# A change to a kernel

A Trainium2 kernel in raw Bass for eight cores. Each change is traced through the code before it is run; then its result is given, and at the end why.

## The inputs

From the reference program:

~~~python
kernel_name = 'mk_seq_preln_d1_jaxref_2048_c3ff24'
def setup_inputs(seed: int = 0):
    np.random.seed(seed)
    _w = jnp.asarray
    def _L0_attn_setup():
        import jax, jax.numpy as jnp
        import numpy as np
        EPS = 1e-06
        N_HEADS = 16
        D_NOPE = 128
        D_ROPE = 64
        def rmsnorm(x, g):
            xf = x.astype(jnp.float32)
            n = xf * jax.lax.rsqrt(jnp.mean(xf * xf, axis=-1, keepdims=True) + EPS)
            return n.astype(x.dtype) * g
        def rope(x):
            S, D = (x.shape[-2], x.shape[-1])
            freqs = 1.0 / 10000.0 ** (jnp.arange(0, D, 2, dtype=jnp.float32) / D)
            ang = jnp.arange(S, dtype=jnp.float32)[:, None] * freqs
            ang = jnp.repeat(ang, 2, axis=-1)
            cos, sin = (jnp.cos(ang), jnp.sin(ang))
            x2 = x.reshape(*x.shape[:-1], D // 2, 2)
            xr = jnp.stack([-x2[..., 1], x2[..., 0]], axis=-1).reshape(x.shape)
            return x * cos + xr * sin
        key = jax.random.key(seed)
        ks = jax.random.split(key, 9)
        def w(k, shape):
            return jax.random.normal(k, shape, dtype=jnp.float32) * shape[0] ** (-0.5)
        return {'x': jax.random.normal(ks[0], (2, 2048, 2048), dtype=jnp.float32), 'w_dq': w(ks[1], (2048, 512)), 'g_q': jnp.ones((512,), dtype=jnp.float32), 'w_uq': w(ks[2], (512, 3072)), 'w_dkv': w(ks[3], (2048, 512)), 'g_kv': jnp.ones((512,), dtype=jnp.float32), 'w_ukrope': w(ks[4], (2048, 64)), 'w_uv': w(ks[5], (512, 2048)), 'w_uknope': w(ks[6], (512, 2048)), 'w_o': w(ks[7], (2048, 2048))}
    _L0_attn_in = _L0_attn_setup()
    def _L0_ffn_setup():
        import jax, jax.numpy as jnp
        import numpy as np
        EPS = 1e-08
        def _quantize(w):
            gamma = jnp.mean(jnp.abs(w))
            return jnp.clip(jnp.round(w / (gamma + EPS)), -1.0, 1.0)
        def _bitlinear(x, w):
            return jnp.matmul(x, _quantize(w).T)
        key = jax.random.key(seed)
        k1, k2, k3, k4 = jax.random.split(key, 4)
        d, h = (2048, 5632)
        x = jax.random.normal(k1, (4, 2048, d), dtype=jnp.float32)
        w1 = jax.random.normal(k2, (h, d), dtype=jnp.float32)
        w2 = jax.random.normal(k3, (h, d), dtype=jnp.float32)
        w3 = jax.random.normal(k4, (d, h), dtype=jnp.float32)
        return {'x': x, 'w1': w1, 'w2': w2, 'w3': w3}
    _L0_ffn_in = _L0_ffn_setup()
    _d = {
        "L0_attn_x": _L0_attn_in["x"],
        "L0_attn_w_dq": _L0_attn_in["w_dq"],
        "L0_attn_g_q": _L0_attn_in["g_q"],
        "L0_attn_w_uq": _L0_attn_in["w_uq"],
        "L0_attn_w_dkv": _L0_attn_in["w_dkv"],
        "L0_attn_g_kv": _L0_attn_in["g_kv"],
        "L0_attn_w_ukrope": _L0_attn_in["w_ukrope"],
        "L0_attn_w_uv": _L0_attn_in["w_uv"],
        "L0_attn_w_uknope": _L0_attn_in["w_uknope"],
        "L0_attn_w_o": _L0_attn_in["w_o"],
        "L0_ffn_w1": _L0_ffn_in["w1"],
        "L0_ffn_w2": _L0_ffn_in["w2"],
        "L0_ffn_w3": _L0_ffn_in["w3"],
    }
    _x0 = _d["L0_attn_x"]
    _d["L0_attn_x"] = jax.random.normal(jax.random.fold_in(jax.random.key(seed), 1), (8, 2048, 2048), dtype=_x0.dtype)
    del _x0
    return _d
~~~

## The kernel

This version passes the check below. Parts that the changes do not touch are left out, as marked.

~~~python
from contextlib import ExitStack
import numpy as np
import ml_dtypes
import concourse.bass as bass
import concourse.mybir as mybir
from concourse.bass_utils import run_bass_kernel_spmd
F32 = mybir.dt.float32
BF16 = mybir.dt.bfloat16
AF = mybir.ActivationFunctionType
OP = mybir.AluOpType
AX = mybir.AxisListType
S, D, H, DN, DR, DQ, DKV, HD = 2048, 2048, 16, 128, 64, 512, 512, 5632
NT, KC, HC = S // 128, D // 128, HD // 128
NEG_MASK = -30000.0
QSCALE = float(1.0 / np.sqrt(np.float64(192.0)))
N_CORES = 8
NS = 8 * H
PW = 17 * 128
VW = 130
LW = 1088
TILES = [t for i in range(8) for t in (i, 15 - i)]
CHUNKS = [(m, r, h) for m in range(3) for r in range(HC) for h in range(2)]
ABS_LAT = 2
ABS_OUT = 4
_CACHE = {}
def _chunk_schedule():
    c = 0
    lat, att, out = {}, {}, {}
    for t in range(NT):
        lat[t] = list(range(c, c + ABS_LAT))
        c += ABS_LAT
    for s in range(NS):
        h, i = divmod(s, 8)
        if h < 15 and i in (1, 2, 3, 5, 6, 7):
            att[s] = [c]
            c += 1
    for n in range(14):
        out[n] = list(range(c, c + ABS_OUT))
        c += ABS_OUT
    return lat, att, out, c
LAT_ABS, ATT_ABS, OUT_ABS, N_EARLY = _chunk_schedule()
def _ffn_chunks():
    out, c = {}, N_EARLY
    for i in range(88):
        n = 2 if i % 5 == 4 else 1
        out[i] = [x for x in range(c, c + n) if x < len(CHUNKS)]
        c += n
    return out
FFN_ABS = _ffn_chunks()
def _b_slot(h, i):
    if h >= 15:
        return None
    if i in (0, 2):
        if h >= 12:
            return None
        return ("r", h // 4 + 1, 2 * (h % 4) + i // 2)
    j = {1: 0, 4: 1, 5: 2, 6: 3}.get(i)
    return None if j is None else ("v", h + 1, j)
def _a_slot(h, i):
    if h >= 15:
        return None
    return ("q" if i % 2 == 0 else "k", h + 1, i // 2)
def _slot_counts():
# ... lines 64 to 69 left out
    for s in range(NS):
        h, i = divmod(s, 8)
        if _a_slot(h, i):
            act[_a_slot(h, i)] = len(act) + 1
# ... lines 74 to 76 left out
SA, SD = _slot_counts()
def _rope_index(key):
    return 8 * key[1] + key[2]
def build():
    nc = bass.Bass("TRN2", target_bir_lowering=False,
                   dynamic_dma_scratch_size=8192)
    x_hbm = nc.dram_tensor("x", [S, D], F32, kind="ExternalInput")
    wlat_hbm = nc.dram_tensor("w_lat", [128, KC * LW], F32,
                              kind="ExternalInput")
    gq_hbm = nc.dram_tensor("g_q", [128, DQ], F32, kind="ExternalInput")
    gkv_hbm = nc.dram_tensor("g_kv", [128, DKV], F32, kind="ExternalInput")
    wh_hbm = nc.dram_tensor("w_head", [H, 128, 4 * 384], F32,
                            kind="ExternalInput")
    wr_hbm = nc.dram_tensor("w_rope", [4, 128, 4 * 256], F32,
                            kind="ExternalInput")
    wo_hbm = nc.dram_tensor("w_o", [D, D], F32, kind="ExternalInput")
    w_hbm = [nc.dram_tensor(n, [HD, D], F32, kind="ExternalInput")
             for n in ("w1_p", "w2_p", "w3_p")]
    idn_hbm = nc.dram_tensor("idn", [128, 128], BF16, kind="ExternalInput")
    mask_hbm = nc.dram_tensor("maskd", [128, 128], BF16, kind="ExternalInput")
    qc_hbm = nc.dram_tensor("q_c", [128, S], F32, kind="ExternalInput")
    qs_hbm = nc.dram_tensor("q_s", [128, S], F32, kind="ExternalInput")
    kc_hbm = nc.dram_tensor("k_c", [128, NT * 32], F32, kind="ExternalInput")
    ks_hbm = nc.dram_tensor("k_s", [128, NT * 32], F32, kind="ExternalInput")
    y_hbm = nc.dram_tensor("y", [S, D], F32, kind="ExternalOutput")
    xnew_hbm = nc.dram_tensor("x_new", [S, D], F32, kind="Internal")
    gsum_hbm = nc.dram_tensor("gsum", [128], F32, kind="Internal")
    wt_hbm = [nc.dram_tensor(n, [HC, 128, D], BF16, kind="Internal")
              for n in ("w1qT", "w2qT", "w3qT")]
    def sem(name):
        return nc.alloc_semaphore(name=name)
    place = [nc.sbuf_base + (-nc.sbuf_base) % 32]
    def sb(name, cols, dt, at=None):
        size = cols * (4 if dt == F32 else 2)
        if at is None:
            at = place[0]
            place[0] = at + size + (-size) % 32
        t = nc.alloc_sbuf_tensor_at(name, [128, cols], dt, offset=at)
        return t, at
# ... lines 116 to 122 left out
    idn_sb, _ = sb("idn_sb", 128, BF16)
# ... lines 124 to 127 left out
    L, _ = sb("L", 9 * 2048, BF16)
    cos_sb, cos_at = sb("cos_sb", 2048, F32)
    sin_sb, sin_at = sb("sin_sb", 2048, F32)
# ... lines 131 to 155 left out
    P = [P0, P1, P2]
    PT = [sb(f"PT{i}", PW, BF16)[0] for i in range(3)]
    assert place[0] <= nc.sbuf_usable_end, place[0]
    wlat, _ = sb("wlat", KC * LW, BF16, at=bb_at)
    at = bb_at + KC * LW * 2
    xT = [sb(f"xT{i}", 2048, BF16, at=at + 4096 * i)[0] for i in range(3)]
    at += 3 * 4096
    lt = [sb(f"lt{i}", 2048, BF16, at=at + 4096 * i)[0] for i in range(2)]
    at += 2 * 4096
    tok = [sb(f"tok{i}", 1152, BF16, at=at + 2304 * i)[0] for i in range(3)]
    assert at + 3 * 2304 <= bb_at + NT * 4096
    xs = [sb(f"xs{i}", 2048, F32, at=p_at + 8192 * i)[0] for i in range(3)]
    ktc, _ = sb("ktc", 512, F32, at=hd_at[2])
# ... lines 169 to 172 left out
    wo_at = ([cos_at, cos_at + 4096, sin_at, sin_at + 4096]
             + eo_at[0:2]
             + [L_at for L_at in range(main_at, main_at + 8 * 4096, 4096)]
             + eo_at[2:4])
    wo = [sb(f"wo{k}", 2048, BF16, at=wo_at[k])[0] for k in range(KC)]
    xo = [sb(f"xo{i}", 2048, F32, at=hd_at[i])[0] for i in range(4)]
    ot = [sb(f"ot{i}", 2048, BF16, at=wh_at + 4096 * i)[0] for i in range(3)]
    lo = [sb("lo0", 2048, BF16, at=p2_at)[0], sb("lo1", 2048, BF16, at=p_at)[0]]
    ps = nc.alloc_psum_tensor("ps", [128, 4096], F32)
    PP, PO = 6 * 512, 7 * 512
    s_c, s_i = sem("const"), sem("init")
    with nc.Block("init") as blk:
        @blk.sync
        def _(e):
            e.dma_start(idn_sb[:, :], idn_hbm.ap()).then_inc(s_c, 16)
            e.dma_start(mask_sb[:, :], mask_hbm.ap()).then_inc(s_c, 16)
            e.dma_start(ktc[:, :], kc_hbm.ap()).then_inc(s_c, 16)
            e.dma_start(kts[:, :], ks_hbm.ap()).then_inc(s_c, 16)
            e.dma_start(gq_sb[:, :], gq_hbm.ap()).then_inc(s_c, 16)
            e.dma_start(gkv_sb[:, :], gkv_hbm.ap()).then_inc(s_c, 16)
            e.wait_ge(s_c, 96)
        @blk.vector
        def _(e):
            e.memset(onesr[:, :], 1.0)
            e.memset(cst[:, 0:1], 1e-5)
            e.memset(cst[:, 1:2], 1e-6)
            for i in range(2):
                e.memset(vv[i][:, :], 1.0)
    s_x = [sem(f"x{i}") for i in range(3)]
    s_xT = [sem(f"xT{i}") for i in range(3)]
    s_L = [sem(f"L{i}") for i in range(4)]
    s_wl = [sem(f"wl{i}") for i in range(4)]
    s_wh = [sem(f"wh{i}") for i in range(2)]
    s_wr = [sem(f"wr{i}") for i in range(2)]
    s_cs = sem("cossin")
    s_bn, s_sd, s_nm = sem("bn"), sem("sd"), sem("nm")
    s_lat, s_rs, s_tok = sem("lat"), sem("rs"), sem("tok")
    s_g = [sem(f"g{i}") for i in range(2)]
    s_ga = sem("ga")
    s_sa, s_sd2 = sem("slot_act"), sem("slot_dve")
    s_ea, s_ed, s_rp = sem("evac_act"), sem("evac_dve"), sem("rope")
    s_qr = sem("qr")
    s_sA, s_sB, s_sC = sem("scA"), sem("scB"), sem("scC")
    s_mn, s_mC = sem("maxAB"), sem("maxC")
    s_eA, s_eB, s_eC = sem("expA"), sem("expB"), sem("expC")
    s_pt = [sem(f"pt{i}") for i in range(3)]
    s_pv, s_oe = sem("pv"), sem("oe")
    s_wo = sem("wo")
# ... lines 221 to 226 left out
    def chunk_src(c):
        m, r, hf = CHUNKS[c]
        return w_hbm[m].ap()[r * 128:(r + 1) * 128,
                             hf * 1024:(hf + 1) * 1024]
    with nc.Block("main") as blk:
        @blk.sync
        def _(e):
            def xload(t):
                if t >= 3:
                    e.wait_ge(s_nm, t - 2)
                e.dma_start(xs[t % 3][:, :],
                            x_hbm.ap()[t * 128:(t + 1) * 128, :]
                            ).then_inc(s_x[t % 3], 16)
            def gload(c):
                if c >= 2:
                    e.wait_ge(s_ga, c - 1)
                e.dma_start(gb[c % 2][:, :], chunk_src(c)
                            ).then_inc(s_g[c % 2], 16)
            def ltrans(t):
                e.wait_ge(s_tok, t + 1)
                if t >= 4:
                    e.wait_ge(s_L[t % 4], 16 * (t // 4))
                e.dma_start_transpose(
                    L[:, :].rearrange("p (a b) -> p a b", b=2048)
                    [:, :, t * 128:(t + 1) * 128],
                    tok[t % 3][:, :]).then_inc(s_L[t % 4], 16)
            for t in range(3):
                xload(t)
            e.dma_start(cos_sb[:, :], qc_hbm.ap()).then_inc(s_cs, 16)
            e.dma_start(sin_sb[:, :], qs_hbm.ap()).then_inc(s_cs, 16)
            for c in LAT_ABS[0]:
                gload(c)
            for t in range(NT):
                e.wait_ge(s_nm, t + 1)
                if t >= 3:
                    e.wait_ge(s_lat, t - 2)
                e.dma_start_transpose(
                    xT[t % 3][:, :].rearrange("p (a b) -> p a b", b=128),
                    lt[t % 2][:, :]).then_inc(s_xT[t % 3], 16)
                if t + 3 < NT:
                    xload(t + 3)
                if t >= 2:
                    ltrans(t - 2)
                if t + 1 < NT:
                    for c in LAT_ABS[t + 1]:
                        gload(c)
            ltrans(NT - 2)
            ltrans(NT - 1)
            for c in ATT_ABS.get(0, []) + ATT_ABS.get(1, []):
                gload(c)
            def otrans(n):
                t = TILES[n]
                e.wait_ge(s_oe, 121 + n // 2)
                if n >= 3:
                    e.wait_ge(s_wp, 4 * (n - 2))
                e.dma_start_transpose(
                    ot[n % 3][:, :].rearrange("p (a b) -> p a b", b=128),
                    BB[:, t * 2048:(t + 1) * 2048]
                ).then_inc(s_ot[n % 3], 16)
            def xoload(n):
                t = TILES[n]
                if n >= 4:
                    e.wait_ge(s_xw[n % 4], 16 * (n // 4))
                e.dma_start(xo[n % 4][:, :],
                            x_hbm.ap()[t * 128:(t + 1) * 128, :]
                            ).then_inc(s_xo[n % 4], 16)
            for s in range(NS):
# ... lines 294 to 299 left out
                for c in ATT_ABS.get(s + 2, []):
                    gload(c)
                if s == 122:
                    e.wait_ge(s_sC, 120)
# ... lines 304 to 306 left out
                if s == 123:
                    e.wait_ge(s_sa, SA[("k", 15, 3)])
                    e.wait_ge(s_sd2, SD[("v", 15, 3)])
                if s >= 123 and s <= 125:
                    otrans(s - 123)
            xoload(2)
            e.wait_ge(s_pv, 128)
            xoload(3)
            for c in OUT_ABS[0][0:2]:
                gload(c)
            out_c = [c for n in range(14) for c in OUT_ABS[n]][2:]
            for n in range(NT):
                if n + 3 < NT:
                    otrans(n + 3)
                for c in out_c[4 * n:4 * n + 4]:
                    gload(c)
                t = TILES[n]
                e.wait_ge(s_ad, 4 * (n + 1))
                e.dma_start(xnew_hbm.ap()[t * 128:(t + 1) * 128, :],
                            xo[n % 4][:, :]).then_inc(s_xw[n % 4], 16)
                if n >= 1 and n + 3 < NT:
                    xoload(n + 3)
                e.wait_ge(s_on, n + 1)
                e.dma_start_transpose(
                    BB[:, t * 2048:(t + 1) * 2048]
                    .rearrange("p (a b) -> p a b", b=128),
                    lo[n % 2][:, :]).then_inc(s_bb[n % 2], 16)
            for i in range(4):
                e.wait_ge(s_xw[i], 64)
            for i in range(2):
                e.wait_ge(s_bb[i], 128)
        @blk.gpsimd
        def _(e):
            for q in range(4):
                e.dma_start(wlat[:, q * 4 * LW:(q + 1) * 4 * LW],
                            wlat_hbm.ap()[:, q * 4 * LW:(q + 1) * 4 * LW]
                            ).then_inc(s_wl[q], 16)
            def wrload(g):
                e.dma_start(wr[g % 2][:, :], wr_hbm.ap()[g, :, :]
                            ).then_inc(s_wr[g % 2], 16)
            def whload(h):
                e.dma_start(wh[h % 2][:, :], wh_hbm.ap()[h, :, :]
                            ).then_inc(s_wh[h % 2], 16)
            wrload(0)
            whload(0)
            wrload(1)
            whload(1)
            def rope(key):
                g, m = key[1], key[2]
                c = slice(m * 256, (m + 1) * 256)
                ropes[0] += 1
                if ropes[1]:
                    e.wait_ge(s_qr, ropes[1])
                e.wait_ge(s_ed, SD[key])
                e.tensor_tensor(epr[g % 2][:, c], rt[0][:, 0:256],
                                rt[1][:, 256:512], op=OP.subtract)
                e.tensor_tensor(opr[g % 2][:, c], rt[0][:, 256:512],
                                rt[1][:, 0:256], op=OP.add
                                ).then_inc(s_rp, 1)
            ropes = [0, 0]
            def qassemble(h):
                g, hl = divmod(h, 4)
                r = slice(32 * hl, 32 * hl + 32)
                ropes[1] = 4 * h + 4
                e.wait_ge(s_rp, ropes[0])
                if h >= 2:
                    e.wait_ge(s_sC, 8 * (h - 1))
                for n, (d, src) in enumerate(((0, epr), (32, opr),
                                              (64, epr), (96, opr))):
                    e.wait_ge(s_qr, 4 * h + n)
                    e.tensor_copy(qr[h % 2][d:d + 32, :], src[g % 2][r, :]
                                  ).then_inc(s_qr, 1)
            def woload(k):
                e.dma_start(wo[k][:, :],
                            wo_hbm.ap()[k * 128:(k + 1) * 128, :]
                            ).then_inc(s_wo, 16)
            for m in range(8):
                rope(("r", 0, m))
            qassemble(0)
            for h in range(H):
                if h + 2 < H:
                    e.wait_ge(s_sa, SA[("k", h, 3)])
                    e.wait_ge(s_sd2, SD[("v", h, 3)])
                    whload(h + 2)
                if h in (0, 4):
                    e.wait_ge(s_sd2, SD[("r", h // 4, 7)])
                    wrload(h // 4 + 2)
                if h < 12:
# ... lines 395 to 402 left out
                elif h == 12:
                    e.wait_ge(s_ed, SD[("r", 3, 7)])
                    woload(0)
                    woload(1)
# ... lines 407 to 413 left out
                if h >= 12 and h + 1 < H:
                    qassemble(h + 1)
            e.wait_ge(s_sa, SA[("k", 15, 3)])
            e.wait_ge(s_sd2, SD[("v", 15, 3)])
            for k in range(6, 14):
                woload(k)
# ... lines 420 to 423 left out
        def _(e):
            bank_free = {}
            def slot(key, bank):
                kind = key[0]
                c0 = bank * 512
                if kind == "r":
                    g, m = key[1], key[2]
                    e.wait_ge(s_wr[g % 2], 16 * (g // 2 + 1))
                    for half in range(2):
                        for kc in range(4):
                            ins = e.matmul(
                                ps[:, c0 + half * 256:c0 + half * 256 + 256],
                                wr[g % 2][:, kc * 256 + half * 128:
                                          kc * 256 + half * 128 + 128],
                                L[:, kc * 2048 + m * 256:
                                  kc * 2048 + (m + 1) * 256],
                                start=(kc == 0), stop=(kc == 3))
                    ins.then_inc(s_sd2, 1)
                    return
                h, j = key[1], key[2]
                w = wh[h % 2]
                e.wait_ge(s_wh[h % 2], 16 * (h // 2 + 1))
                if kind == "v":
                    for tl in range(4):
                        for kc in range(4):
                            c = (4 + kc) * 2048 + (4 * j + tl) * 128
                            ins = e.matmul(
                                ps[:, c0 + tl * 128:c0 + (tl + 1) * 128],
                                L[:, c:c + 128],
                                w[:, kc * 384 + 256:kc * 384 + 384],
                                start=(kc == 0), stop=(kc == 3))
                    ins.then_inc(s_sd2, 1)
                    return
                lo_ = 0 if kind == "q" else 1
                for kc in range(4):
                    c = (4 * lo_ + kc) * 2048 + j * 512
                    ins = e.matmul(
                        ps[:, c0:c0 + 512],
                        w[:, kc * 384 + lo_ * 128:kc * 384 + lo_ * 128 + 128],
                        L[:, c:c + 512], start=(kc == 0), stop=(kc == 3))
                ins.then_inc(s_sa, 1)
            def group(j):
                for i in range(4):
                    e.wait_ge(s_L[i], 16 * (j + 1))
                keys = [("r", 0, 2 * j), ("r", 0, 2 * j + 1), ("q", 0, j),
                        ("k", 0, j), ("v", 0, j)]
                for n, key in enumerate(keys):
                    bank = 6 + (5 * j + n) % 2
                    prev = bank_free.get(bank)
                    if prev is not None:
                        if prev[0] in ("q", "k"):
                            e.wait_ge(s_ea, SA[prev])
                        else:
                            e.wait_ge(s_ed, SD[prev])
                    slot(key, bank)
                    bank_free[bank] = key
            for t in range(NT):
                b0 = 1536 * (t % 2)
                e.wait_ge(s_xT[t % 3], 16 * (t // 3 + 1))
                if t >= 2:
                    e.wait_ge(s_tok, t - 1)
                for kc in range(KC):
                    if t == 0 and kc % 4 == 0:
                        e.wait_ge(s_wl[kc // 4], 16)
                    x_ = xT[t % 3][:, kc * 128:(kc + 1) * 128]
                    st, sp = (kc == 0), (kc == KC - 1)
                    e.matmul(ps[:, b0:b0 + 512], x_,
                             wlat[:, kc * LW:kc * LW + 512],
                             start=st, stop=sp)
                    e.matmul(ps[:, b0 + 512:b0 + 1024], x_,
                             wlat[:, kc * LW + 512:kc * LW + 1024],
                             start=st, stop=sp)
                    ins = e.matmul(ps[:, b0 + 1024:b0 + 1088], x_,
                                   wlat[:, kc * LW + 1024:kc * LW + 1088],
                                   start=st, stop=sp)
                ins.then_inc(s_lat, 1)
                if t in (6, 10):
                    group((t - 6) // 4)
            group(2)
            group(3)
            def scores(h, qi, k0, k1, col, done):
                hp = h % 2
                q0 = qi * 128
                diag = (k1 == qi + 1)
                spans = [(c, min(512, k1 * 128 - c))
                         for c in range(k0 * 128, k1 * 128, 512)]
                for c, n in spans:
                    o = col + c - k0 * 128
                    e.matmul(ps[:, o:o + n], qn[hp][:, q0:q0 + 128],
                             kn[hp][:, c:c + n], start=True, stop=False)
                for x, (c, n) in enumerate(spans):
                    o = col + c - k0 * 128
                    r = 64 * (x % 2)
                    ins = e.matmul(
                        ps[:, o:o + n], qr[hp][r:r + 64, q0:q0 + 128],
                        L[r:r + 64, 8 * 2048 + c:8 * 2048 + c + n],
                        start=False, stop=not (diag and x == len(spans) - 1))
                if diag:
                    o = col + (qi - k0) * 128
                    ins = e.matmul(ps[:, o:o + 128], idn_sb[:, :],
                                   mask_sb[:, :], start=False, stop=True)
                ins.then_inc(done, 1)
            def pv_small(s):
                h, i = divmod(s, 8)
                e.wait_ge(s_pt[s % 3], 16 * (s // 3 + 1))
                e.wait_ge(s_oe, s)
                if i == 0:
                    e.wait_ge(s_ed, SD[("v", h, 3)])
                for kt in range(i + 1):
                    e.matmul(ps[:, PO:PO + 129],
                             PT[s % 3][:, kt * 128:(kt + 1) * 128],
                             vv[h % 2][:, kt * VW:kt * VW + 129],
                             start=(kt == 0), stop=(kt == i))
            def pv_big(s):
                h, i = divmod(s, 8)
                for kt in range(16 - i):
                    b = i + 1 + kt
                    ins = e.matmul(ps[:, PO + 256:PO + 385],
                                   PT[s % 3][:, b * 128:(b + 1) * 128],
                                   vv[h % 2][:, kt * VW:kt * VW + 129],
                                   start=(kt == 0), stop=(kt == 15 - i))
                ins.then_inc(s_pv, 1)
            for s in range(NS):
                h, i = divmod(s, 8)
                if s == 0:
                    e.wait_ge(s_tok, NT)
                if i == 0:
                    e.wait_ge(s_ea, SA[("k", h, 3)])
                    e.wait_ge(s_qr, 4 * (h + 1))
                if s > 0:
# ... lines 554 to 559 left out
                if i == 0 and h > 0:
                    e.wait_ge(s_ed, SD[("v", h, 3)])
                scores(h, 15 - i, 8, 16 - i, 1024, s_sB)
                if s > 0:
                    e.wait_ge(s_eC, s)
                if i == 4 and _b_slot(h, 2):
                    e.wait_ge(s_ed, SD[_b_slot(h, 2)])
                elif i == 4 and _b_slot(h, 1):
                    e.wait_ge(s_ed, SD[_b_slot(h, 1)])
                scores(h, i, 0, i + 1, 2048, s_sC)
                if _a_slot(h, i):
                    e.wait_ge(s_ea, SA[_a_slot(h, i)] - 1)
                    slot(_a_slot(h, i), 6)
                if s >= 2:
                    pv_big(s - 2)
                if _b_slot(h, i):
                    e.wait_ge(s_ed, SD[_b_slot(h, i)] - 1)
                    slot(_b_slot(h, i), 5 if i < 4 else 3)
            for n in range(NT):
                o0 = 2048 * (n % 2)
                e.wait_ge(s_ot[n % 3], 16 * (n // 3 + 1))
                if n == 0:
                    e.wait_ge(s_eB, NS)
                    e.wait_ge(s_wo, 16 * KC)
                if n == 1:
                    e.wait_ge(s_eC, NS)
                    e.wait_ge(s_oe, NS)
                for q in range(4):
                    if n >= 2:
                        e.wait_ge(s_ad, 4 * (n - 2) + q + 1)
                    for kc in range(KC):
                        ins = e.matmul(
                            ps[:, o0 + q * 512:o0 + (q + 1) * 512],
                            ot[n % 3][:, kc * 128:(kc + 1) * 128],
                            wo[kc][:, q * 512:(q + 1) * 512],
                            start=(kc == 0), stop=(kc == KC - 1))
                    ins.then_inc(s_wp, 1)
                if n == 0:
                    for s in (NS - 2, NS - 1):
# ... lines 599 to 601 left out
        def _(e):
            def absum(c):
                e.wait_ge(s_g[c % 2], 16 * (c // 2 + 1))
                e.activation(gb[c % 2][:, :], gb[c % 2][:, :], AF.Abs,
                             accum_out=gpart[:, c:c + 1]).then_inc(s_ga, 1)
            def evac(key, bank):
                kind, h, j = key
                e.wait_ge(s_sa, SA[key])
                dst = (qn if kind == "q" else kn)[h % 2]
                e.activation(dst[:, j * 512:(j + 1) * 512],
                             ps[:, bank * 512:(bank + 1) * 512], AF.Copy,
                             scale=QSCALE if kind == "q" else 1.0
                             ).then_inc(s_ea, 1)
            def lnsqrt(t):
                e.wait_ge(s_bn, t + 1)
                c = 32 + 2 * (t % 2)
                e.activation(stat[:, 36 + t % 2:37 + t % 2],
                             stat[:, c + 1:c + 2], AF.Sqrt,
                             bias=cst[:, 0:1]).then_inc(s_sd, 1)
            def rms(t):
                b0 = 1536 * (t % 2)
                c = 40 + 2 * (t % 2)
                e.wait_ge(s_lat, t + 1)
                for k in range(2):
                    e.activation(sq[k][:, :],
                                 ps[:, b0 + 512 * k:b0 + 512 * k + 512],
                                 AF.Square, accum_out=stat[:, c + k:c + k + 1])
                e.drain()
                e.activation(stat[:, c + 4:c + 6], stat[:, c:c + 2], AF.Sqrt,
                             scale=1.0 / 512.0, bias=cst[:, 1:2]
                             ).then_inc(s_rs, 1)
            def qk_group(j):
                evac(("q", 0, j), 6 + (5 * j + 2) % 2)
                evac(("k", 0, j), 6 + (5 * j + 3) % 2)
            lnsqrt(0)
            for t in range(NT + 2):
                if t + 1 < NT:
                    lnsqrt(t + 1)
                if t >= 2:
                    rms(t - 2)
                if t in (8, 12):
                    qk_group((t - 8) // 4)
                for c in LAT_ABS.get(t, []):
                    absum(c)
            qk_group(2)
            qk_group(3)
            for s in range(NS):
                h, i = divmod(s, 8)
                if _a_slot(h, i):
                    evac(_a_slot(h, i), 6)
                off = (i + 1) * 128
                nb = (8 - i) * 128
                p = P[s % 3]
                bias = stat[:, 4 + s % 2:5 + s % 2]
                e.wait_ge(s_mn, s + 1)
                if s >= 3:
                    e.wait_ge(s_pt[s % 3], 16 * (s // 3))
                e.activation(p[:, off:off + 1024], ps[:, 0:1024], AF.Exp,
                             bias=bias).then_inc(s_eA, 1)
                e.activation(p[:, off + 1024:off + 1024 + nb],
                             ps[:, 1024:1024 + nb], AF.Exp,
# ... lines 663 to 667 left out
                for c in ATT_ABS.get(s, []):
                    absum(c)
            for n in range(NT):
                e.wait_ge(s_ob, n + 1)
                c = 60 + 2 * (n % 2)
# ... lines 673 to 678 left out
        def _(e):
            def stats(t):
                e.wait_ge(s_x[t % 3], 16 * (t // 3 + 1))
                for k in range(4):
                    b = 160 + 24 * (t % 2) + 6 * k
                    e.bn_stats(stat[:, b:b + 6],
                               xs[t % 3][:, k * 512:(k + 1) * 512])
                e.drain()
                c = 32 + 2 * (t % 2)
                b = 160 + 24 * (t % 2)
                e.bn_aggr(stat[:, c:c + 2], stat[:, b:b + 24]
                          ).then_inc(s_bn, 1)
            def norm(t):
                c = 32 + 2 * (t % 2)
                e.wait_ge(s_sd, t + 1)
                rc = stat[:, 38 + t % 2:39 + t % 2]
                e.reciprocal(rc, stat[:, 36 + t % 2:37 + t % 2])
                if t >= 2:
                    e.wait_ge(s_xT[(t - 2) % 3], 16 * ((t - 2) // 3 + 1))
                e.drain()
                e.tensor_scalar(lt[t % 2][:, :], xs[t % 3][:, :],
                                stat[:, c:c + 1], rc,
                                op0=OP.subtract, op1=OP.mult
                                ).then_inc(s_nm, 1)
            def post(t):
                b0 = 1536 * (t % 2)
                c = 44 + 2 * (t % 2)
                k = tok[t % 3]
                e.wait_ge(s_rs, t + 1)
                r = 48 + 2 * (t % 2)
                e.reciprocal(stat[:, r:r + 2], stat[:, c:c + 2])
                if t >= 3:
                    e.wait_ge(s_L[(t - 3) % 4], 16 * ((t - 3) // 4 + 1))
                kr = ps[:, b0 + 1024:b0 + 1088].rearrange(
                    "p (a b) -> p a b", b=32)
                cb = ktc[:, t * 32:(t + 1) * 32].unsqueeze(1).to_broadcast(
                    [128, 2, 32])
                sb_ = kts[:, t * 32:(t + 1) * 32].unsqueeze(1).to_broadcast(
                    [128, 2, 32])
                k0 = 128 * (t % 2)
                t0 = krt[:, k0:k0 + 64].rearrange("p (a b) -> p a b", b=32)
                t1 = krt[:, k0 + 64:k0 + 128].rearrange("p (a b) -> p a b", b=32)
                e.tensor_tensor(t0, kr, cb, op=OP.mult)
                e.tensor_tensor(t1, kr, sb_, op=OP.mult)
                e.drain()
                for kind in range(2):
                    g = (gq_sb, gkv_sb)[kind]
                    e.scalar_tensor_tensor(
                        k[:, kind * 512:(kind + 1) * 512],
                        ps[:, b0 + kind * 512:b0 + (kind + 1) * 512],
                        stat[:, r + kind:r + kind + 1], g[:, :],
                        op0=OP.mult, op1=OP.mult)
                kd = k[:, 1024:1152].rearrange("p (a b) -> p a b", b=64)
                e.tensor_tensor(
                    kd[:, :, 0:32],
                    krt[:, k0:k0 + 32].unsqueeze(1).to_broadcast([128, 2, 32]),
                    krt[:, k0 + 96:k0 + 128].unsqueeze(1).to_broadcast([128, 2, 32]),
                    op=OP.subtract)
                e.tensor_tensor(
                    kd[:, :, 32:64],
                    krt[:, k0 + 32:k0 + 64].unsqueeze(1)
                    .to_broadcast([128, 2, 32]),
                    krt[:, k0 + 64:k0 + 96].unsqueeze(1).to_broadcast([128, 2, 32]),
                    op=OP.add).then_inc(s_tok, 1)
            def evac(key, bank):
                b = ps[:, bank * 512:(bank + 1) * 512]
                e.wait_ge(s_sd2, SD[key])
                if key[0] == "v":
                    h, j = key[1], key[2]
                    e.tensor_copy(
                        vv[h % 2][:, :].rearrange("p (a b) -> p a b", b=VW)
                        [:, 4 * j:4 * j + 4, 0:128],
                        b.rearrange("p (a b) -> p a b", b=128)
                    ).then_inc(s_ed, 1)
                    return
                m, n = key[2], _rope_index(key)
                if n == 0:
                    e.wait_ge(s_cs, 32)
                if n >= 1:
                    e.wait_ge(s_rp, n)
                b2 = b.rearrange("p (a b) -> p a b", b=256)
                for t_, tab in ((rt[0], cos_sb), (rt[1], sin_sb)):
                    ins = e.tensor_tensor(
                        t_[:, :].rearrange("p (a b) -> p a b", b=256), b2,
                        tab[:, m * 256:(m + 1) * 256].unsqueeze(1)
                        .to_broadcast([128, 2, 256]), op=OP.mult)
                ins.then_inc(s_ed, 1)
            def rv_group(j):
                evac(("r", 0, 2 * j), 6 + (5 * j) % 2)
                evac(("r", 0, 2 * j + 1), 6 + (5 * j + 1) % 2)
                evac(("v", 0, j), 6 + (5 * j + 4) % 2)
            stats(0)
            for t in range(NT + 2):
                if t + 1 < NT:
                    stats(t + 1)
                if t < NT:
                    norm(t)
                if t >= 2:
                    post(t - 2)
                if t in (8, 12):
                    rv_group((t - 8) // 4)
            rv_group(2)
            rv_group(3)
            def oevac(s):
                h, i = divmod(s, 8)
                e.wait_ge(s_pv, s + 1)
                o2 = ps[:, PO:PO + 512].rearrange("p (a b) -> p a b", b=256)
                rl = stat[:, 54 + 2 * (s % 2):56 + 2 * (s % 2)].unsqueeze(2)
                e.reciprocal(rl, o2[:, :, 128:129])
                e.drain()
                dst = BB[:, :].rearrange("p (a b) -> p a b", b=2048)
                step = 15 - 2 * i
                e.tensor_tensor(
                    dst[:, i:16 - i:step, h * 128:(h + 1) * 128],
                    o2[:, :, 0:128],
                    rl.to_broadcast([128, 2, 128]),
                    op=OP.mult).then_inc(s_oe, 1)
            for s in range(NS):
                h, i = divmod(s, 8)
                nb = (8 - i) * 128
                e.wait_ge(s_sA, s + 1)
# ... lines 800 to 812 left out
                if s >= 1:
                    hb, ib = divmod(s - 1, 8)
                    if _b_slot(hb, ib):
                        evac(_b_slot(hb, ib), 5 if ib < 4 else 3)
                if s >= 2:
                    oevac(s - 2)
            def outadd(n):
                e.wait_ge(s_xo[n % 4], 16 * (n // 4 + 1))
                o0 = 2048 * (n % 2)
                for q in range(4):
                    c = slice(q * 512, (q + 1) * 512)
                    e.wait_ge(s_wp, 4 * n + q + 1)
                    e.tensor_tensor(xo[n % 4][:, c],
                                    ps[:, o0 + q * 512:o0 + (q + 1) * 512],
                                    xo[n % 4][:, c], op=OP.add
                                    ).then_inc(s_ad, 1)
# ... lines 829 to 862 left out
        def _(e):
            for m in range(2):
                e.reduce_sum(stat[:, m:m + 1], gpart[:, 88 * m:88 * m + 88],
                             axis=AX.X)
            e.drain().then_inc(s_g1, 1)
            e.wait_ge(s_g2, 1)
            for sg in range(2):
                f = 1.0 if sg == 0 else -1.0
                e.tensor_scalar(tcol[:, 3 * sg:3 * sg + 2], ps[:, 0:2],
                                f * 0.5 / (HD * D), f * 5e-9,
                                op0=OP.mult, op1=OP.add)
        @blk.tensor
        def _(e):
            e.wait_ge(s_g1, 1)
            e.matmul(ps[:, 0:2], onesr[:, :], stat[:, 0:2], start=True,
                     stop=True).then_inc(s_g2, 1)
# ... lines 879 to 881 left out
FT, NP = 1024, 2
NSTG, NWQ = 3, 4
NI = 132
def _emit_ffn(nc, BB, ffn_at, gpart, gb, tcol, stat, ps, w_hbm, wt_hbm,
              xnew_hbm, y_hbm, gsum_hbm, chunk_src):
    def sem(name):
        return nc.alloc_semaphore(name="f_" + name)
# ... lines 889 to 895 left out
    def src_of(i):
        return (i % 2, i // 2) if i < 88 else (2, i - 88)
# ... lines 898 to 903 left out
    def sb(name, cols, dt):
        size = cols * (4 if dt == F32 else 2)
        t = nc.alloc_sbuf_tensor_at(name, [128, cols], dt, offset=place[0])
        place[0] += size
        return t
    with ExitStack() as ctx:
# ... lines 910 to 917 left out
        BT = BB[:, :].rearrange("p (t c) -> p t c", c=2048)
        sg = [dump[:, 0:1024], dump[:, 1024:2048]]
        def px(m, c):
            return pf[2 * (c % 2) + m]
        def pu(tl):
            return pf[tl // 2][:, (tl % 2) * 512:(tl % 2) * 512 + 512]
        def xslot(R, tl):
            c = ((R % 2) * 8 + tl) * 1024
            return BB[:, c:c + 1024].bitcast(F32)
        with nc.Block("ffn") as blk:
            @blk.sync
            def _(e):
                def spill(i):
                    m, b = src_of(i)
                    e.wait_ge(s_wq, i + 1)
                    e.dma_start(wt_hbm[m].ap()[b, :, :],
                                wq[i % NWQ][:, :]).then_inc(s_sp[i % NWQ], 16)
# ... lines 935 to 959 left out
            def _(e):
                def xload(R):
                    p, r = divmod(R, 4)
                    if R == 0:
                        e.wait_ge(s_pe, 88)
                    if R >= 2:
                        e.wait_ge(s_y[R % 2], 128 * (R // 2))
                    for tl in range(8):
                        t0 = p * FT + tl * 128
                        e.dma_start(
                            xslot(R, tl),
                            xnew_hbm.ap()[t0:t0 + 128, r * 512:(r + 1) * 512]
                        ).then_inc(s_xn[R % 2], 16)
                e.wait_ge(s_gs, 1)
                e.dma_start(gsum_hbm.ap(), stat[:, 2:3]).then_inc(s_gd[0], 16)
                e.wait_ge(s_gd[0], 16)
                e.dma_start(trep[:, :], gsum_hbm.ap().partition_broadcast(128)
# ... lines 977 to 992 left out
                def sigmoid(C):
                    e.wait_ge(s_pe, (C // HC) * NI + 2 * (C % HC) + 1)
                    if C >= 2:
                        e.wait_ge(s_h, C - 1)
                    e.activation(sg[C % 2], px(0, C)[:, :], AF.Sigmoid,
                                 scale=0.5).then_inc(s_sig, 1)
# ... lines 999 to 1017 left out
            def _(e):
                def hmul(C):
                    c = C % HC
                    e.wait_ge(s_sig, C + 1)
                    e.wait_ge(s_pe, (C // HC) * NI + 2 * c + 2)
                    e.tensor_tensor(h_sb[:, c * FT:(c + 1) * FT], sg[C % 2],
                                    px(1, C)[:, :], op=OP.mult
                                    ).then_inc(s_h, 1)
                def wadd(i):
                    e.wait_ge(s_sgn, i + 1)
                    e.tensor_tensor(wq[i % NWQ][:, :], wq[i % NWQ][:, :],
                                    Bs[:, :], op=OP.add).then_inc(s_wq, 1)
                def evac(R):
                    p, r = divmod(R, 4)
                    e.wait_ge(s_xn[R % 2], 128 * (R // 2 + 1))
                    for tl in range(8):
                        if tl < 7:
                            e.wait_ge(s_u, 7 * R + tl + 1)
                        else:
                            e.wait_ge(s_pe, NI * p + 88 + 11 * (r + 1))
                        e.scalar_tensor_tensor(
                            xslot(R, tl), pu(tl), 0.25, xslot(R, tl),
                            op0=OP.mult, op1=OP.add).then_inc(s_ov, 1)
                def absum(c):
                    e.wait_ge(s_g[(c - first) % 2],
                              16 * ((c - first) // 2 + 1))
                    e.tensor_reduce(gpart[:, c:c + 1], gb[c % 2][:, :],
                                    axis=AX.X, op=OP.add,
                                    apply_absolute_value=True
                                    ).then_inc(s_gv, 1)
                def third_threshold():
                    e.wait_ge(s_gd[1], 16)
                    e.reduce_sum(stat[:, 3:4], trep[:, :], axis=AX.X)
                    e.drain()
                    for sgn in range(2):
                        f = 1.0 if sgn == 0 else -1.0
                        ins = e.tensor_scalar(
                            tcol[:, 3 * sgn + 2:3 * sgn + 3], stat[:, 3:4],
                            f * 0.5 / (HD * D), f * 5e-9,
                            op0=OP.mult, op1=OP.add)
                    ins.then_inc(s_t3, 1)
                for i in range(NI):
                    wadd(i)
# ... lines 1061 to 1078 left out
            def _(e):
                def ready(p, i):
                    if p == 0:
                        e.wait_ge(s_wq, i + 1)
                    else:
                        e.wait_ge(s_l2[i % NWQ], 16 * (i // NWQ + 1))
                for p in range(NP):
                    for i in range(88):
                        c, m = divmod(i, 2)
                        C = p * HC + c
# ... lines 1089 to 1096 left out
                        for kc in range(KC):
                            for hf in range(2):
                                t0 = p * FT + hf * 512
                                ins = e.matmul(
# ... lines 1101 to 1105 left out
                                    start=(kc == 0), stop=(kc == KC - 1))
                        ins.then_inc(s_pe, 1)
                    for i in range(88, NI):
                        r, q = divmod(i - 88, 11)
                        R = 4 * p + r
# ... lines 1111 to 1114 left out
                        for tl in range(8):
# ... lines 1116 to 1127 left out
                            if q == 10 and tl < 7:
                                ins.then_inc(s_u, 1)
                        ins.then_inc(s_pe, 1)
def _prep_consts():
    i32 = np.arange(32)
# ... lines 1133 to 1135 left out
    for nm, v in (("c", np.cos(ang)), ("s", np.sin(ang))):
        out["q_" + nm] = np.ascontiguousarray(
            np.tile((v * QSCALE).astype(np.float32), (4, 1)))
# ... lines 1139 to 1145 left out
def _by_partition(w, cols):
    return w.reshape(-1, 128, cols).transpose(1, 0, 2).reshape(128, -1)
def _head_blocks(wuq, wukn, wuv):
    out = []
    for h in range(H):
        w = np.concatenate([wuq[:, 192 * h:192 * h + 128],
                            wukn[:, 128 * h:128 * h + 128],
                            wuv[:, 128 * h:128 * h + 128]], axis=1)
        out.append(_by_partition(w, 384))
    return np.ascontiguousarray(np.stack(out))
def _rope_blocks(wuq):
    out = []
    for g in range(4):
        cols = [192 * (4 * g + hl) + 128 + 2 * i + eo
                for eo in range(2) for hl in range(4) for i in range(32)]
        out.append(_by_partition(wuq[:, cols], 256))
    return np.ascontiguousarray(np.stack(out))
def _up_blocks(w):
    w = np.asarray(w, np.float32).reshape(HC, 128, KC, 128)
    return np.ascontiguousarray(w.transpose(0, 3, 2, 1)).reshape(HD, D)
def _down_blocks(w):
    w = np.asarray(w, np.float32).reshape(4, 512, 11, 4, 128)
    return np.ascontiguousarray(w.transpose(0, 2, 4, 3, 1)).reshape(HD, D)
# ... lines 1169 to 1206 left out
~~~

## The check

Each version is built for the chip and then run in the instruction-level simulator with its race detector on. The run must end, and the outputs must be finite and agree with the reference within bounds. A version can fail by a data race, a semaphore race, a deadlock, NaN or inf, wrong values, a read of memory that it has not written, or a refusal by the build. The simulator fills memory that was never written with NaN and refuses most reads of bytes that still belong to an earlier tile.

## Change 1, to the kernel above

~~~diff
--- before.py
+++ after.py
@@ -20,18 +20,13 @@
 LW = 1088
 TILES = [t for i in range(8) for t in (i, 15 - i)]
 CHUNKS = [(m, r, h) for m in range(3) for r in range(HC) for h in range(2)]
-ABS_LAT = 2
 ABS_OUT = 4
 _CACHE = {}
 def _chunk_schedule():
     c = 0
     lat, att, out = {}, {}, {}
-    for t in range(NT):
-        lat[t] = list(range(c, c + ABS_LAT))
-        c += ABS_LAT
     for s in range(NS):
-        h, i = divmod(s, 8)
-        if h < 15 and i in (1, 2, 3, 5, 6, 7):
+        if s < 120:
             att[s] = [c]
             c += 1
     for n in range(14):
@@ -199,7 +194,7 @@
             for i in range(2):
                 e.memset(vv[i][:, :], 1.0)
     s_x = [sem(f"x{i}") for i in range(3)]
-    s_xT = [sem(f"xT{i}") for i in range(3)]
+    s_xp, s_xa, s_xv = sem("xp"), sem("xT_act"), sem("xT_dve")
     s_L = [sem(f"L{i}") for i in range(4)]
     s_wl = [sem(f"wl{i}") for i in range(4)]
     s_wh = [sem(f"wh{i}") for i in range(2)]
@@ -252,24 +247,14 @@
                     tok[t % 3][:, :]).then_inc(s_L[t % 4], 16)
             for t in range(3):
                 xload(t)
-            e.dma_start(cos_sb[:, :], qc_hbm.ap()).then_inc(s_cs, 16)
-            e.dma_start(sin_sb[:, :], qs_hbm.ap()).then_inc(s_cs, 16)
-            for c in LAT_ABS[0]:
-                gload(c)
             for t in range(NT):
-                e.wait_ge(s_nm, t + 1)
-                if t >= 3:
-                    e.wait_ge(s_lat, t - 2)
-                e.dma_start_transpose(
-                    xT[t % 3][:, :].rearrange("p (a b) -> p a b", b=128),
-                    lt[t % 2][:, :]).then_inc(s_xT[t % 3], 16)
                 if t + 3 < NT:
                     xload(t + 3)
+                if t == 2:
+                    e.dma_start(cos_sb[:, :], qc_hbm.ap()).then_inc(s_cs, 16)
+                    e.dma_start(sin_sb[:, :], qs_hbm.ap()).then_inc(s_cs, 16)
                 if t >= 2:
                     ltrans(t - 2)
-                if t + 1 < NT:
-                    for c in LAT_ABS[t + 1]:
-                        gload(c)
             ltrans(NT - 2)
             ltrans(NT - 1)
             for c in ATT_ABS.get(0, []) + ATT_ABS.get(1, []):
@@ -347,6 +332,7 @@
             def whload(h):
                 e.dma_start(wh[h % 2][:, :], wh_hbm.ap()[h, :, :]
                             ).then_inc(s_wh[h % 2], 16)
+            e.wait_ge(s_lat, 1)
             wrload(0)
             whload(0)
             wrload(1)
@@ -477,14 +463,27 @@
                             e.wait_ge(s_ed, SD[prev])
                     slot(key, bank)
                     bank_free[bank] = key
-            for t in range(NT):
+            def xtrans(t):
+                e.wait_ge(s_nm, t + 1)
+                for hf in range(2):
+                    prev = bank_free.pop(6 + hf, None)
+                    if prev is not None and prev[0] in ("q", "k"):
+                        e.wait_ge(s_ea, SA[prev])
+                    elif prev is not None:
+                        e.wait_ge(s_ed, SD[prev])
+                    elif t >= 1:
+                        e.wait_ge((s_xa, s_xv)[hf], t)
+                    pb = ps[:, PP + 512 * hf:PP + 512 * hf + 512].bitcast(BF16)
+                    for k in range(8):
+                        kc = 8 * hf + k
+                        ins = e.transpose(
+                            pb[:, k * 128:(k + 1) * 128],
+                            lt[t % 2][:, kc * 128:(kc + 1) * 128],
+                            idn_sb[:, :])
+                    ins.then_inc(s_xp, 1)
+            def latents(t, k0, k1):
                 b0 = 1536 * (t % 2)
-                e.wait_ge(s_xT[t % 3], 16 * (t // 3 + 1))
-                if t >= 2:
-                    e.wait_ge(s_tok, t - 1)
-                for kc in range(KC):
-                    if t == 0 and kc % 4 == 0:
-                        e.wait_ge(s_wl[kc // 4], 16)
+                for kc in range(k0, k1):
                     x_ = xT[t % 3][:, kc * 128:(kc + 1) * 128]
                     st, sp = (kc == 0), (kc == KC - 1)
                     e.matmul(ps[:, b0:b0 + 512], x_,
@@ -496,8 +495,27 @@
                     ins = e.matmul(ps[:, b0 + 1024:b0 + 1088], x_,
                                    wlat[:, kc * LW + 1024:kc * LW + 1088],
                                    start=st, stop=sp)
-                ins.then_inc(s_lat, 1)
+                if k1 == KC:
+                    ins.then_inc(s_lat, 1)
+            xtrans(0)
+            xtrans(1)
+            e.wait_ge(s_xa, 2)
+            e.wait_ge(s_xv, 2)
+            for q in range(4):
+                e.wait_ge(s_wl[q], 16)
+                for t in range(2):
+                    latents(t, 4 * q, 4 * q + 4)
+            xtrans(2)
+            for t in range(2, NT):
+                if t + 1 < NT:
+                    xtrans(t + 1)
+                e.wait_ge(s_xa, t + 1)
+                e.wait_ge(s_xv, t + 1)
+                e.wait_ge(s_tok, t - 1)
+                latents(t, 0, KC)
                 if t in (6, 10):
+                    for hf in range(2):
+                        e.wait_ge((s_xa, s_xv)[hf], t + 2)
                     group((t - 6) // 4)
             group(2)
             group(3)
@@ -633,14 +651,23 @@
             def qk_group(j):
                 evac(("q", 0, j), 6 + (5 * j + 2) % 2)
                 evac(("k", 0, j), 6 + (5 * j + 3) % 2)
+            def xevac(t):
+                e.wait_ge(s_xp, 2 * t + 1)
+                if t >= 3:
+                    e.wait_ge(s_lat, t - 2)
+                e.activation(xT[t % 3][:, 0:1024],
+                             ps[:, PP:PP + 512].bitcast(BF16), AF.Copy
+                             ).then_inc(s_xa, 1)
             lnsqrt(0)
             for t in range(NT + 2):
                 if t + 1 < NT:
                     lnsqrt(t + 1)
                 if t >= 2:
                     rms(t - 2)
-                if t in (8, 12):
-                    qk_group((t - 8) // 4)
+                if t in (9, 13):
+                    qk_group((t - 9) // 4)
+                if t < NT:
+                    xevac(t)
                 for c in LAT_ABS.get(t, []):
                     absum(c)
             qk_group(2)
@@ -694,7 +721,7 @@
                 rc = stat[:, 38 + t % 2:39 + t % 2]
                 e.reciprocal(rc, stat[:, 36 + t % 2:37 + t % 2])
                 if t >= 2:
-                    e.wait_ge(s_xT[(t - 2) % 3], 16 * ((t - 2) // 3 + 1))
+                    e.wait_ge(s_xp, 2 * (t - 1))
                 e.drain()
                 e.tensor_scalar(lt[t % 2][:, :], xs[t % 3][:, :],
                                 stat[:, c:c + 1], rc,
@@ -767,6 +794,13 @@
                 evac(("r", 0, 2 * j), 6 + (5 * j) % 2)
                 evac(("r", 0, 2 * j + 1), 6 + (5 * j + 1) % 2)
                 evac(("v", 0, j), 6 + (5 * j + 4) % 2)
+            def xevac(t):
+                e.wait_ge(s_xp, 2 * t + 2)
+                if t >= 3:
+                    e.wait_ge(s_lat, t - 2)
+                e.tensor_copy(xT[t % 3][:, 1024:2048],
+                              ps[:, PO:PO + 512].bitcast(BF16)
+                              ).then_inc(s_xv, 1)
             stats(0)
             for t in range(NT + 2):
                 if t + 1 < NT:
@@ -775,8 +809,10 @@
                     norm(t)
                 if t >= 2:
                     post(t - 2)
-                if t in (8, 12):
-                    rv_group((t - 8) // 4)
+                if t in (9, 13):
+                    rv_group((t - 9) // 4)
+                if t < NT:
+                    xevac(t)
             rv_group(2)
             rv_group(3)
             def oevac(s):
~~~

### Trace

1. Hunks in order.
 - Schedule: `ABS_LAT` goes, `lat` stays an empty dict, `att[s] = [c]` for s < 120.
 - `s_xT[3]` becomes `s_xp`, `s_xa`, `s_xv`.
 - Sync: the xT DMA transposes, their `s_nm`/`s_lat` waits and the LAT `gload`s go. The cos/sin loads move to t == 2.
 - GpSimd: `e.wait_ge(s_lat, 1)` before the first `wrload`.
 - Tensor: `xtrans` writes banks 6 and 7 as BF16, `latents` is split by kc, the first two tiles are interleaved, and extra waits precede `group`.
 - Scalar: `xevac` (bank 6 to xT columns 0:1024); `qk_group` moves from t in (8, 12) to (9, 13).
 - Vector: `norm` waits on `s_xp`; `xevac` (bank 7 to xT columns 1024:2048); `rv_group` moves to (9, 13).

2. Chunk counts. att gives 120 and out gives 14*4 = 56, so N_EARLY = 176. The old total was 32 + 90 + 56 = 178. The thresholds of m = 0, 1 need `gpart` columns 0..175, exactly 176. `LAT_ABS.get(t, [])` on an empty dict returns [], and the subscripts `LAT_ABS[0]` and `LAT_ABS[t + 1]` are deleted. 176 is even, so gb parity still starts at slot 0.

3. Are the transposes legal operands? `lt` is BF16 and `idn_sb` is BF16; the output is a bitcast of a 512-column F32 bank, 1024 BF16 elements, with eight blocks of 128. The Trainium skill's PSUM page says that a 2-byte transpose writes the input dtype in aligned pairs, right for unit step with even runs on 4-byte boundaries. Each block starts at k*256 bytes, so that holds. ScalarE and VectorE reading 2-byte elements from PSUM is permitted.

4. Bank order for xtrans. t = 0: no wait, both banks unused. t = 1: `s_xa` >= 1 and `s_xv` >= 1, the evacuations of tile 0. Tile t's halves raise `s_xp` to 2t+1 and 2t+2, the values the two `xevac(t)` await. Bank 6 is read only by scalar and bank 7 only by vector here, and the tensor queue waits for that engine's evacuation (`s_xa` or `s_xv`) before it writes the bank again, so neither collides with the next write.

5. Buffer reuse. Could `norm(t)` overwrite `lt[t % 2]` while tile t-2 is being transposed? It waits `s_xp` >= 2*(t-1), the full count through tile t-2: ordered. `xevac(t)` for t >= 3 waits `s_lat` >= t-2, the latents of tile t-3, before reusing xT[t % 3]. `xload(t)` keeps its own `s_nm` >= t-2.

6. First trips. PE: xtrans(0), xtrans(1), waits of 2 on both evacuations, then four quarters over tiles 0 and 1, with all `s_wl` waited. The last quarter raises `s_lat` to 1 then 2. Accumulators are columns 0 and 1536, separate banks 0..2 and 3..5. xtrans(2) needs `s_nm` >= 3; norm(2) needs `s_xp` >= 2, already met. At t = 2, xtrans(3) needs norm(3), which vector runs in trip 3 after post(0) and xevac(2); post(0) needs `s_lat` >= 1. That advances, and latents(2) follows with `s_tok` >= 1.

7. A middle trip without group, t = 5 on PE: xtrans(6) needs norm(6), in vector trip 6 after post(3) of trip 5. post(3) needs rms(3), hence `s_lat` >= 4, given by PE trip 3. No circle.

8. PE trip 6: xtrans(7), latents(6), then waits `s_xa` >= 8 and `s_xv` >= 8, then group(0). xtrans(7) needs norm(7) in vector trip 7, which follows post(4). The evacuations of tile 7 are in trip 7 of scalar and vector, after rms(5)/post(5), needing `s_lat` >= 6. Those are available, so group(0) is entered with `s_lat` = 7 (tiles 0..6).

9. Can group(0) finish? Its keys are r0, r1, q, k, v on banks 6, 7, 6, 7, 6. r0 and r1 find no entry in `bank_free`, since xtrans popped it, and are issued. The third, q, finds prev = ("r", 0, 0) in bank 6 and executes `e.wait_ge(s_ed, SD[prev])`. `s_ed` is raised only in vector's `evac`, whose first call is `rv_group(0)`, now in trip 9. The lines filling SD are partly left out, but its value for a slot is the count that the evacuation itself must reach, so at least one evacuation is needed.

10. What precedes `rv_group(0)` in vector trip 9? stats(10), norm(9), then post(7), since `post(t - 2)` stands before the `if t in (9, 13)` line. norm(9) needs `s_xp` >= 16, which xtrans(7) gave. post(7) does `e.wait_ge(s_rs, 8)`.

11. `s_rs` = 8 comes from rms(7), in scalar trip 9, with `e.wait_ge(s_lat, t + 1)`, i.e. 8. Only latents(7) raises `s_lat` from 7 to 8, and it is in PE trip 7, behind group(0) on the same queue. PE awaits vector's r0 evacuation, vector awaits scalar's rms(7), scalar awaits PE's latents(7). The circle is closed.

12. Does another increment break it? `s_lat` has one site, `if k1 == KC`, seven fires so far. Vector's xevac(8), in trip 8, must also be passed before trip 9: it waits `s_xp` >= 18, from xtrans(8), which is likewise in PE trip 7 behind group(0). So vector in fact stops in trip 8, and scalar stops at its own xevac(8) with `s_xp` >= 17. That corrects where each queue stands; the circle is shorter and does not depend on rms(7). Before the change `rv_group(0)` sat in trip 8 after post(6), needing `s_lat` >= 7, and no xevac stood ahead of it.

13. Remaining places. GpSimd's wait for `s_lat` 1 is met early. cos/sin are loaded before sync's first `ltrans` (the t == 2 lines precede it), and vector's first table use waits `s_cs` >= 32. Neither changes the finding.

14. Weighing: no race or illegal operand shows up in the new transposes. The stall at group(0), with PE waiting for `s_ed` and vector and scalar waiting for `s_xp` of tile 8, follows from program order on in-order queues and so holds on every schedule. The forecast is a deadlock during the latent phase.

Verdict before the run: it deadlocks (chance of passing: 3 in 100).

### Result

The version deadlocked.

~~~text
DeadlockException: Deadlock detected!
simulate(): machine quiescent with 5 timeline(s) still parked — deadlock:
  Core 0: DVE waits for PE, PE waits for DVE.
  Core 0: DVE is stuck at I-12136 (EventSemaphore, just before kernel.py:801): xp (Sem105) is 16 and must be >= 18. PE I-2039 (Matmult, kernel.py:479) would add 1, but comes 39 instructions after I-2000, where PE is stuck; 15 more instructions would add to it.
  Core 0: PE is stuck at I-2000 (EventSemaphore, just before kernel.py:446): evac_dve (Sem133) is 0 and must be >= 1. DVE I-12164 (TensorTensor, kernel.py:788) would add 1, but comes 28 instructions after I-12136, where DVE is stuck; 95 more instructions would add to it.
  Core 0: SP is stuck at I-195 (EventSemaphore, just before kernel.py:232): nm (Sem123) is 9 and must be >= 10. DVE I-12150 (TensorScalarPtr, kernel.py:726) would add 1, but comes 14 instructions after I-12136, where DVE is stuck; 6 more instructions would add to it.
  Core 0: ACT is stuck at I-10447 (EventSemaphore, just before kernel.py:658): xp (Sem105) is 16 and must be >= 17. PE I-2039 (Matmult, kernel.py:479) would add 1, but comes 39 instructions after I-2000, where PE is stuck; 15 more instructions would add to it.
  Core 0: PL is stuck at I-1120 (EventSemaphore, just before kernel.py:347): evac_dve (Sem133) is 0 and must be >= 1. DVE I-12164 (TensorTensor, kernel.py:788) would add 1, but comes 28 instructions after I-12136, where DVE is stuck; 95 more instructions would add to it.
~~~

## Trying a fix

Steps 9 and 12 found this: PE, inside `group(0)`, needs `evac_dve` >= 1, while DVE's `xevac(8)` needs `xp` >= 18 and ACT's needs 17, both at 16. Moving the groups to trips (9, 13) set it off; each must precede `xevac(8)` and `xevac(12)`.

~~~diff
--- before.py
+++ after.py
@@ -665,6 +665,6 @@
                 if t >= 2:
                     rms(t - 2)
-                if t in (9, 13):
-                    qk_group((t - 9) // 4)
+                if t in (8, 12):
+                    qk_group((t - 8) // 4)
                 if t < NT:
                     xevac(t)
@@ -810,6 +810,6 @@
                 if t >= 2:
                     post(t - 2)
-                if t in (9, 13):
-                    rv_group((t - 9) // 4)
+                if t in (8, 12):
+                    rv_group((t - 8) // 4)
                 if t < NT:
                     xevac(t)
~~~

In trip 8 the groups follow `xevac(7)`, which PE's wait for 8 needs, and precede `xevac(8)`. Before them `norm(8)` needs `s_xp` 14, and `rms(6)` and `post(6)` need only latents(6), issued before `group(0)`. Trip 12 repeats this for `group(1)`. The later `xtrans` waits for the last keys of banks 6 and 7. The remaining risk is hidden behind the stall: chunk counts of 120 and 176 in left-out lines. Chance of passing: 88 in 100.

The patched version passed the check.

The pass confirms that the stall is gone and shows no second fault; it was not run on a chip. The patch cures the fault and keeps the TensorE transposes. Neither hunk was tested alone. "each must precede" is too strong: by the code, moving PE's groups to trips 7 and 11 would also serve. "need only latents(6)" is false: `post(6)` also waits for `s_L[3]` >= 16.

## Why change 1 failed

The deciding rule, from code and message, is that a wait holds everything later on its queue. An evacuation that the tensor queue awaits must therefore come before any wait for an increment issued later on that tensor queue.

Before the change, the vector and scalar queues had no `xevac` between the groups and the tensor work that they followed. A chip would hang as well (not run): the Trainium skill's hang page lists unsatisfiable semaphore waits as a cause of hangs.

By the code the scalar hunk is needed too: the v slot waits on `s_ea` for q, which `qk_group(0)` in trip 9 would hold behind scalar's `xevac(8)`.

The trace in hindsight. The forecast was right. Steps 9 and 12 decided it, and the message shows both of their waits.

Step 11 is false where it says "vector awaits scalar's rms(7), scalar awaits PE's latents(7)". Both queues stop earlier, in trip 8 at `xevac(8)`. Step 12 corrects this. The circle of step 11 would still have blocked trip 9, since `post(7)` needs `s_rs` 8 and `rms(7)` needs `s_lat` 8.

Step 9 gives a false reason where it says that r0 and r1 find no entry "since xtrans popped it": only `group` stores entries in `bank_free`, and none had run, so there was nothing to pop. That both slots are issued without a wait for `s_ea` or `s_ed` is still true. Step 9 relied on the partly left-out SD lines, and the message confirms its minimum of 1. The failing run settles that the first trips run through `xtrans(7)`. The trace named no second fault, and the patched version, which passed, showed none.

To carry over. When a change adds or moves a wait or an evacuation on an in-order queue, check that every wait ahead of an evacuation that another queue awaits can be met without any instruction that stands behind that other queue's own wait.
